# A change to a kernel

A Trainium2 kernel in raw Bass. Each change is traced through the code before it is run; then its result is given, and at the end why.

## The inputs

The reference program's inputs, by name, type and shape:

~~~text
L0_attn_inputs: float32 [8, 512, 128]
L0_attn_wq0: float32 [128, 128]
L0_attn_wq1: float32 [128, 128]
L0_attn_wk0: float32 [128, 128]
L0_attn_wk1: float32 [128, 128]
L0_attn_wv: float32 [128, 128]
L0_attn_wo: float32 [128, 128]
L0_attn_l0: float32 [8]
L0_attn_l1: float32 [8]
L0_attn_l2: float32 [8]
L0_attn_l3: float32 [8]
L0_attn_ln_w: float32 [16, 8]
L0_attn_ln_b: float32 [16, 8]
L0_ffn_gate_w: float32 [128, 4]
L0_ffn_gate_b: float32 [4]
L0_ffn_sw1: float32 [2, 128, 512]
L0_ffn_sb1: float32 [2, 512]
L0_ffn_sw2: float32 [2, 512, 128]
L0_ffn_sb2: float32 [2, 128]
L0_ffn_rw1: float32 [4, 128, 512]
L0_ffn_rb1: float32 [4, 512]
L0_ffn_rw2: float32 [4, 512, 128]
L0_ffn_rb2: float32 [4, 128]
L1_attn_Wq: float32 [128, 128]
L1_attn_bq: float32 [128]
L1_attn_Wk: float32 [128, 128]
L1_attn_bk: float32 [128]
L1_attn_Wv: float32 [128, 128]
L1_attn_bv: float32 [128]
L1_attn_Wo: float32 [128, 128]
L1_attn_bo: float32 [128]
L1_ffn_router_w: float32 [64, 128]
L1_ffn_correction_bias: float32 [64]
L1_ffn_up_w: float32 [64, 128, 64]
L1_ffn_down_w: float32 [64, 64, 128]
L1_ffn_shared_up_w: float32 [128, 256]
L1_ffn_shared_down_w: float32 [256, 128]
L2_attn_ln_w: float32 [128]
L2_attn_ln_b: float32 [128]
L2_attn_Wq: float32 [128, 128]
L2_attn_Wk: float32 [128, 128]
L2_attn_Wv: float32 [128, 256]
L2_attn_conv_q: float32 [128, 4]
L2_attn_conv_k: float32 [128, 4]
L2_attn_conv_v: float32 [256, 4]
L2_attn_Wb: float32 [128, 4]
L2_attn_Wa: float32 [128, 4]
L2_attn_A_log: float32 [4]
L2_attn_dt_bias: float32 [4]
L2_attn_Wg: float32 [128, 256]
L2_attn_norm_w: float32 [64]
L2_attn_Wo: float32 [256, 128]
L2_ffn_gate_w: float32 [128, 8]
L2_ffn_gate_b: float32 [8]
L2_ffn_w1: float32 [8, 128, 512]
L2_ffn_b1: float32 [8, 512]
L2_ffn_w2: float32 [8, 512, 128]
L2_ffn_b2: float32 [8, 128]
L3_attn_Wq: float32 [128, 1024]
L3_attn_Wk: float32 [128, 1024]
L3_attn_Wv: float32 [128, 1024]
L3_attn_Wo: float32 [1024, 128]
L3_attn_bo: float32 [128]
L3_attn_rel_pos_bias: float32 [16, 128]
L3_ffn_w_gate: int32 [384, 128]
L3_ffn_w_up: int32 [384, 128]
L3_ffn_w_down: int32 [128, 384]
~~~

## The kernel

This version passes the check below. Parts that the changes do not touch are left out, as marked.

~~~python
from contextlib import ExitStack, contextmanager
import numpy as np
import concourse.bass as bass
from concourse import mybir
P = 128
D = 128
B, T = 8, 512
NT = B * T // P
QT = T // P
EPS = 1e-5
ALU = mybir.AluOpType
ACT = mybir.ActivationFunctionType
AX = mybir.AxisListType
F32 = mybir.dt.float32
BF16 = mybir.dt.bfloat16
I32 = mybir.dt.int32
class Phase:
    def __init__(self, nc, ctx, name, tail):
        self.nc, self.ctx, self.name, self.sems, self.tail = nc, ctx, name, [], tail
    def sb(self, name, shape, dt=F32):
        return self.ctx.enter_context(self.nc.sbuf_tensor(f"{self.name}_{name}", shape, dt))
    def ps(self, name, shape, dt=F32):
        return self.ctx.enter_context(self.nc.psum_tensor(f"{self.name}_{name}", shape, dt))
    def sem(self, name):
        s = self.ctx.enter_context(self.nc.semaphore(f"{self.name}_{name}"))
        self.sems.append(s)
        return s
@contextmanager
def phase(nc, name):
# ... lines 30 to 41 stand in the diff
    return eng.snap(n * per + plus)
class Chain:
    def __init__(self, eng, sem, per):
        self.eng, self.sem, self.per, self.k = eng, sem, per, 0
    def step(self, n):
        self.base, self.k = scaled(self.eng, n, self.per), 0
    def did(self, ins):
        self.k += 1
        return ins.then_inc(self.sem, 1)
    def wait(self):
        self.eng.wait_ge(self.sem, self.base + self.k)
    def link(self, ins):
        self.did(ins)
        self.wait()
    def over(self):
        assert self.k == self.per, (self.k, self.per)
def norm_phase(nc, R, name, combine, second=None, store=None):
    with phase(nc, name) as p:
        NV = 2 if second else 1
        per = (QT + 1) * NV + (2 if combine else 0)
        ex = p.sb("ex", [P, 2, T])
        xn = p.sb("xn", [P, 2, QT, D])
        xm = p.sb("xm", [P, 2, QT, D])
        stats = p.sb("stats", [P, 2, QT, 6])
        mv = p.sb("mv", [P, 2, QT, 2])
# ... lines 67 to 77 left out
        s_xT = p.sem("xT")
        with nc.Block() as block:
            @block.gpsimd
            def _(pool):
                nc.gpsimd.memset(half[:, :], -0.5).then_inc(s_half, 1)
                pool.wait_ge(s_half, 1)
                with pool.Fori(0, B // 2) as i:
                    for u in range(2):
                        n = i * 2 + u
                        for v in range(NV):
                            pool.wait_ge(s_var, scaled(pool, n, NV, v + 1))
                            nc.gpsimd.tensor_tensor(rs[:, u], ve[:, u], half[:, :], ALU.pow).then_inc(s_rs, 1)
            @block.scalar
            def _(act):
                def body(i, first, last):
# ... lines 93 to 99 left out
                    for u in range(2):
                        n = i * 2 + u
                        for v in range(NV):
# ... lines 103 to 105 left out
                            else:
                                nc.scalar.activation(R.xn2T[:, bass.ds(n * T, T)], pT[:, (v + u * NV) % 2], ACT.Identity,
# ... lines 108 to 182 left out
def project_phase(nc, R, name, wqk, bqk, wv, bv, parts, vtok, qscale=None, mean=None):
    M2 = len(wqk)
    with phase(nc, name) as p:
# ... lines 186 to 195 left out
        s_w = p.sem("w")
# ... lines 197 to 219 left out
        with nc.Block() as block:
            @block.sync
            def _(sp):
# ... lines 223 to 231 left out
                with sp.Fori(0, NBODY) as i:
                    at = At(sp, i)
                    for g in range(2 * M2):
                        u, m = divmod(g, M2)
# ... lines 236 to 329 left out
def attend_phase(nc, R, name, maps, parts, ext, gain, vtok, heads, masks=None, lamb=None, negmax=None):
# ... lines 331 to 338 left out
    IT = UN * QT
    DV = DH + 1
    with phase(nc, name) as p:
# ... lines 342 to 382 left out
        with nc.Block() as block:
# ... lines 384 to 438 left out
            def _(pe):
# ... lines 440 to 442 left out
                def pass1(at, h, r, early):
                    u, (x, j) = h % NB, divmod(r, QT)
# ... lines 445 to 458 left out
                def pass2(at, g, s, early):
                    kt, x = divmod(s, UN)
# ... lines 461 to 516 left out
            def _(act):
                def expo(at, g, s, first):
                    kt, x = divmod(s, UN)
# ... lines 520 to 606 left out
def outproj_phase(nc, R, name, heads, wo, bo=None, ln=None, mask=None):
    with phase(nc, name) as p:
# ... lines 609 to 620 left out
        s_w, s_eps, s_var, s_rs = p.sem("w"), p.sem("eps"), p.sem("var"), p.sem("rs")
# ... lines 622 to 630 left out
        with nc.Block() as block:
            @block.sync
            def _(sp):
                sp.dma_start(w[:, :], wo).then_inc(s_w, 16)
                if bo is not None:
                    sp.dma_start(bt[:, :, :], bo).then_inc(s_w, 16)
                if ln is not None:
                    sp.dma_start(lw[:, 0], ln[0]).then_inc(s_w, 16)
                    sp.dma_start(lw[:, 1], ln[1]).then_inc(s_w, 16)
# ... lines 640 to 724 left out
def lambda_phase(nc, t, lam):
    with phase(nc, "lam") as p:
# ... lines 727 to 731 left out
        with nc.Block() as block:
            @block.sync
            def _(sp):
                for k in range(4):
                    sp.dma_start(l[:, k], t[f"l{k}"].partition_broadcast(P)).then_inc(s_in, 16)
            @block.vector
            def _(dve):
                dve.wait_ge(s_in, 64)
                nc.vector.tensor_tensor(pr[:, :, :], l[:, 0::2], l[:, 1::2], ALU.mult)
                dve.drain()
                nc.vector.reduce_sum(dot[:, :], pr[:, :, :], AX.X).then_inc(s_dot, 1)
                dve.wait_ge(s_e, 1)
                nc.vector.tensor_scalar(e[:, :], e[:, :], 0.8, None, ALU.subtract)
                dve.drain()
                nc.vector.tensor_tensor(lam[:, :], e[:, 0:1], e[:, 1:2], ALU.add)
            @block.scalar
            def _(act):
                act.wait_ge(s_dot, 1)
                nc.scalar.activation(e[:, :], dot[:, :], ACT.Exp).then_inc(s_e, 1)
def layer0_attention(nc, R, t):
    with ExitStack() as ctx:
        keep = lambda name, shape: ctx.enter_context(nc.sbuf_tensor(name, shape, F32))
# ... lines 754 to 758 left out
        project_phase(nc, R, "proj0", [t[k] for k in ("wq0", "wk0", "wq1", "wk1")], t["zero4"], t["wv"], t["zero1"], parts, vtok,
                      qscale=t["qscale0"])
        attend_phase(nc, R, "att0", 2, parts, t["ext0"], t["gain0"], vtok, heads, masks=t["masks"], lamb=lam)
        outproj_phase(nc, R, "out0", heads, t["wo"], ln=(t["ln_w0"], t["ln_b0"]))
def logits_phase(nc, R, name, gw, gb, NE, lg, xT=None):
    xT = R.xnT if xT is None else xT
    with phase(nc, name) as p:
        w = p.sb("w", [P, NE])
        b = p.sb("b", [NE, 1])
        lT = p.sb("lT", [NE, 2, T])
        pl = p.ps("pl", [P, 2, T])
        pt = p.ps("pt", [P, 2, T])
        s_w, s_l, s_lT, s_t, s_lg = p.sem("w"), p.sem("l"), p.sem("lT"), p.sem("t"), p.sem("lg")
        NBODY = B // 2
        with nc.Block() as block:
            @block.sync
            def _(sp):
                sp.dma_start(w[:, :], gw).then_inc(s_w, 16)
                sp.dma_start(b[:, :], gb).then_inc(s_w, 16)
            @block.tensor
            def _(pe):
                pe.wait_ge(s_w, 32)
                def body(i, first, last):
                    at = At(pe, i)
                    for u in range(2):
# ... lines 784 to 789 stand in the diff
                        pe.nop(nofuse=True)
                        for q in range(QT):
                            ins = nc.tensor.transpose(pt[:, u, q * NE:(q + 1) * NE], lT[:, u, q * P:(q + 1) * P], R.ident[:NE, :NE])
                        ins.then_inc(s_t, 1)
                run_bodies(pe, NBODY, body)
            @block.scalar
            def _(act):
                act.wait_ge(s_w, 32)
                def body(i, first, last):
                    at = At(act, i)
                    for u in range(2):
                        act.wait_ge(s_l, at(2, u + 1))
# ... lines 802 to 807 stand in the diff
                run_bodies(act, NBODY, body)
def top2_phase(nc, R, name, lg, NE, lower, wts, normalise, capacity=None, constants=None):
    with phase(nc, name) as p:
        mx = p.sb("mx", [P, NT, 1])
        sm = p.sb("sm", [P, NT, 1])
        pr = p.sb("pr", [P, NT, NE])
        gt = p.sb("gt", [P, NT, NE * NE])
        eq = p.sb("eq", [P, NT, NE * NE])
        lo = p.sb("lo", [P, NE * NE])
        rank = p.sb("rank", [P, NT, NE])
        s_c, s_sub, s_exp, s_sel, s_cnt = p.sem("c"), p.sem("sub"), p.sem("exp"), p.sem("sel"), p.sem("cnt")
        if capacity:
            tri = p.sb("tri", [P, 2, P])
            cnt = p.sb("cnt", [P, NT, NE])
            tot = p.sb("tot", [P, NT, NE])
            run = p.sb("run", [P, NE, NT])
            one = p.sb("one", [P, NT])
            pc = p.ps("pc", [P, 2, T])
        v3 = lambda a: a.rearrange("p t (e f) -> p t e f", e=NE)
        wide = lambda a: a.broadcast_to([P, NT, NE])
        with nc.Block() as block:
            @block.sync
            def _(sp):
                sp.dma_start(lo[:, :], lower).then_inc(s_c, 16)
                if capacity:
                    sp.dma_start(tri[:, 0], constants["upto"]).then_inc(s_c, 16)
                    sp.dma_start(tri[:, 1], constants["ones"]).then_inc(s_c, 16)
            @block.scalar
            def _(act):
                act.wait_ge(s_sub, 1)
                nc.scalar.activation(pr[:, :, :], pr[:, :, :], ACT.Exp).then_inc(s_exp, 1)
            if capacity:
                @block.tensor
                def _(pe):
                    pe.wait_ge(s_c, 48)
                    pe.wait_ge(s_sel, 1)
                    flat = rank[:, :, :].rearrange("p t e -> p (t e)")
                    nc.tensor.matmul(pc[:, 0, :NT * NE], tri[:, 0], flat, start=True, stop=True)
                    nc.tensor.matmul(pc[:, 1, :NT * NE], tri[:, 1], flat, start=True, stop=True).then_inc(s_cnt, 1)
            @block.vector
            def _(dve):
                def then(ins):
                    dve.drain()
                then(nc.vector.reduce_max(mx[:, :, 0], lg[:, :, :], AX.X))
                nc.vector.tensor_tensor(pr[:, :, :], lg[:, :, :], wide(mx[:, :, :]), ALU.subtract).then_inc(s_sub, 1)
# ... lines 853 to 882 left out
                    then(nc.vector.tensor_scalar(cnt[:, :, :], cnt[:, :, :], capacity + 0.5, None, ALU.is_lt))
                    then(nc.vector.tensor_tensor(w, w, cnt[:, :, :], ALU.mult))
def turn_weights_phase(nc, R, name, wts, NE, wT, b2=None):
    with phase(nc, name) as p:
        st = p.sb("st", [P, 2, QT, NE])
        wt = p.sb("wt", [NE, 2, T])
        b = p.sb("b", [NE, D]) if b2 is not None else None
        pt = p.ps("pt", [P, 2, T])
        pf = p.ps("pf", [P, 2, T])
        s_b, s_st, s_t, s_wt, s_f, s_out = p.sem("b"), p.sem("st"), p.sem("t"), p.sem("wt"), p.sem("f"), p.sem("out")
        NBODY = B // 2
        with nc.Block() as block:
            if b2 is not None:
                @block.sync
                def _(sp):
                    sp.dma_start(b[:, :], b2).then_inc(s_b, 16)
            @block.vector
            def _(dve):
                if b2 is None:
                    nc.vector.memset(R.f[:, :, :], 0.0)
                def body(i, first, last):
                    at = At(dve, i)
                    for u in range(2):
                        n = i * 2 + u
                        if not first:
# ... lines 908 to 913 stand in the diff
                            nc.vector.tensor_copy(R.f[:, bass.ds(n * QT, QT), :].rearrange("p q d -> p (q d)"), pf[:, u]).then_inc(s_out, 1)
                run_bodies(dve, NBODY, body)
            @block.scalar
            def _(act):
                def body(i, first, last):
                    at = At(act, i)
                    for u in range(2):
                        act.wait_ge(s_t, at(2, u + 1))
                        if b2 is not None:
                            if not first:
                                act.wait_ge(s_f, at(2, u - 1))
                            nc.scalar.activation(wt[:, u], pt[:NE, u], ACT.Copy).then_inc(s_wt, 1)
                        else:
                            nc.scalar.activation(wT[:NE, bass.ds((i * 2 + u) * T, T)], pt[:NE, u], ACT.Copy).then_inc(s_wt, 1)
                run_bodies(act, NBODY, body)
            @block.tensor
            def _(pe):
                if b2 is not None:
                    pe.wait_ge(s_b, 16)
                def body(i, first, last):
                    at = At(pe, i)
                    for u in range(2):
                        pe.wait_ge(s_st, at(2, u + 1))
                        if not first:
                            pe.wait_ge(s_wt, at(2, u - 1))
# ... lines 939 to 944 stand in the diff
                                pe.wait_ge(s_out, at(2, u - 1))
                            for q in range(QT):
                                ins = nc.tensor.matmul(pf[:, u, q * P:(q + 1) * P], wt[:, u, q * P:(q + 1) * P], b[:, :], start=True, stop=True)
                            ins.then_inc(s_f, 1)
                run_bodies(pe, NBODY, body)
def experts_phase(nc, R, name, NE, w1, b1, w2, wts, U=4):
    with phase(nc, name) as p:
        a1 = p.sb("a1", [P, 2, U, P])
        a2 = p.sb("a2", [P, 2, U, D])
        bb = p.sb("bb", [P, NE, U])
        bs = p.sb("bs", [P, 2, U])
        h = p.sb("h", [P, 2, T])
        ws = p.sb("ws", [P, 2, QT, 1])
        ph = p.ps("ph", [P, 2, T])
        po = p.ps("po", [P, 2, T])
        s_b = p.sem("b")
        s_w = [p.sem("w0"), p.sem("w1")]
        s_bs = p.sem("bs")
        s_up = p.sem("up")
        s_h = p.sem("h")
        s_o = p.sem("o")
        s_f = p.sem("f")
        NBODY = NE // 2
        IT = 2 * B
        with nc.Block() as block:
            @block.sync
            def _(sp):
                sp.dma_start(bb[:, :, :], b1).then_inc(s_b, 16)
                def body(i, first, last):
                    at = At(sp, i)
                    for v in range(2):
                        e = i * 2 + v
                        if not first:
                            sp.wait_ge(s_o, at(IT, B * (v - 1)))
                        sp.dma_start(a1[:, v].rearrange("p u f -> p (u f)"), w1[bass.ds(e, 1), :, :].rearrange("o p f -> (o p) f")).then_inc(s_w[v], 16)
                        sp.dma_start(a2[:, v].rearrange("p u f -> p (u f)"), w2[bass.ds(e, 1), :, :].rearrange("o p f -> (o p) f")).then_inc(s_w[v], 16)
                run_bodies(sp, NBODY, body)
            @block.gpsimd
            def _(pool):
                pool.wait_ge(s_b, 16)
                def body(i, first, last):
                    at = At(pool, i)
                    for v in range(2):
                        if not first:
                            pool.wait_ge(s_h, at(IT * U, B * U * (v - 1)))
                        nc.gpsimd.tensor_copy(bs[:, v], bb[:, bass.ds(i * 2 + v, 1), :].rearrange("p o u -> p (o u)")).then_inc(s_bs, 1)
                run_bodies(pool, NBODY, body)
            @block.tensor
# ... lines 993 to 1001 stand in the diff
                    def down(g, u):
                        v, b = divmod(g, B)
                        if u == 0 and not (first and g < 2):
                            pe.wait_ge(s_f, at(IT, g - 1))
                        pe.wait_ge(s_h, at(IT * U, g * U + u + 1))
                        for q in range(QT):
                            ins = nc.tensor.matmul(po[:, g % 2, q * P:(q + 1) * P], h[:, u % 2, q * P:(q + 1) * P], a2[:, v, u],
# ... lines 1009 to 1023 stand in the diff
                def body(i, first, last):
                    at = At(act, i)
                    for g in range(IT):
                        v = g // B
                        if g % B == 0:
                            act.wait_ge(s_bs, at(2, v + 1))
                        for u in range(U):
                            k = g * U + u
                            act.wait_ge(s_up, at(IT * U, k + 1))
                            nc.scalar.activation(h[:, u % 2], ph[:, u % 2], ACT.Relu, bias=bs[:, v, u:u + 1]).then_inc(s_h, 1)
                run_bodies(act, NBODY, body)
            @block.vector
            def _(dve):
                def body(i, first, last):
                    at = At(dve, i)
                    for g in range(IT):
                        v, b = divmod(g, B)
                        dve.drain()
                        nc.vector.tensor_copy(ws[:, g % 2], wts[:, b * QT:(b + 1) * QT, bass.ds(i * 2 + v, 1)])
                        dve.drain()
                        dve.wait_ge(s_o, at(IT, g + 1))
                        for q in range(QT):
                            ft = R.f[:, b * QT + q]
                            ins = nc.vector.scalar_tensor_tensor(out=ft, in0=po[:, g % 2, q * P:(q + 1) * P], scalar=ws[:, g % 2, q],
                                                                 in1=ft, op0=ALU.mult, op1=ALU.add)
                        ins.then_inc(s_f, 1)
                run_bodies(dve, NBODY, body)
def layer0_gate(nc, R, t):
    with ExitStack() as ctx:
        lg = ctx.enter_context(nc.sbuf_tensor("lg0", [P, NT, 4], F32))
        wts = ctx.enter_context(nc.sbuf_tensor("wts0", [P, NT, 6], F32))
        logits_phase(nc, R, "lg_0", t["gw0"], t["gb0"], 4, lg)
        top2_phase(nc, R, "top0", lg, 4, t["lower4"], wts, False)
        with phase(nc, "half0") as p:
            with nc.Block() as block:
                @block.vector
                def _(dve):
                    nc.vector.memset(wts[:, :, 4:6], 0.5)
        turn_weights_phase(nc, R, "turn0", wts, 6, None, b2=t["b2_0"])
        experts_phase(nc, R, "ex0", 6, t["w1_0"], t["b1_0"], t["w2_0"], wts)
def pick_phase(nc, R, name, negmax, total, count, mask):
    with phase(nc, name) as p:
        N = B * NH
        GONE = -3.0e38
        sp_ = p.sb("sp", [P, QT, N])
# ... lines 1069 to 1073 left out
        s_sp, s_t, s_mk, s_m = p.sem("sp"), p.sem("t"), p.sem("mk"), p.sem("m")
        scale = DH ** -0.5
        with nc.Block() as block:
            @block.vector
            def _(dve):
# ... lines 1079 to 1088 left out
                full, more = divmod(count, 8)
# ... lines 1090 to 1101 left out
            def _(pe):
                pe.wait_ge(s_sp, 1)
                for q in range(QT):
                    ins = nc.tensor.transpose(pT[:, q * P:(q + 1) * P], sp_[:, q], R.ident[:, :])
                ins.then_inc(s_t, 1)
                pe.wait_ge(s_mk, 1)
                for q in range(QT):
                    ins = nc.tensor.transpose(pM[:, q * P:(q + 1) * P], mk[:, q * P:(q + 1) * P], R.ident[:, :])
                ins.then_inc(s_m, 1)
def layer1_attention(nc, R, t):
    with ExitStack() as ctx:
        keep = lambda name, shape: ctx.enter_context(nc.sbuf_tensor(name, shape, F32))
# ... lines 1114 to 1124 left out
def route_phase(nc, R, name, lg, cbias, comb):
    NE, G, M = 64, 8, 8
    CH = 8
    with phase(nc, name) as p:
# ... lines 1129 to 1147 left out
        with nc.Block() as block:
            @block.sync
            def _(sp):
                sp.dma_start(cb[:, :], cbias[0]).then_inc(s_in, 16)
                sp.dma_start(lo[:, :], cbias[1]).then_inc(s_in, 16)
            @block.scalar
            def _(act):
                nc.scalar.activation(sc[:, :, :], lg[:, :, :], ACT.Sigmoid).then_inc(s_sg, 1)
# ... lines 1156 to 1204 left out
def pairs_phase(nc, R, name, NPAIR, w1, w2, sel, cA, cB):
    NC = cB.shape[0]
    with phase(nc, name) as p:
# ... lines 1208 to 1215 left out
        s_w = [p.sem("w0"), p.sem("w1")]
        s_sel = p.sem("sel")
        s_up = p.sem("up")
# ... lines 1219 to 1224 left out
        IT = 2 * B
        with nc.Block() as block:
            @block.sync
            def _(sp):
                def body(i, first, last):
                    at = At(sp, i)
                    for v in range(2):
                        e = i * 2 + v
                        if not first:
                            sp.wait_ge(s_o, at(IT, B * (v - 1)))
                        for k, src in enumerate((w1, w2, sel)):
                            dst = a[:, v, k] if k < 2 else a[:, v, 2:].rearrange("p k f -> p (k f)")
                            sp.dma_start(dst, src[bass.ds(e, 1), :, :].rearrange("o p f -> (o p) f")).then_inc(s_w[v], 16)
                run_bodies(sp, NBODY, body)
# ... lines 1239 to 1259 left out
            def _(pe):
                def body(i, first, last):
                    at = At(pe, i)
                    def up(g, first):
                        v, b = (g // B) % 2, g % B
                        if g % B == 0:
                            pe.wait_ge(s_w[v], at(48, 48 * (g // IT + 1)))
                            pe.wait_ge(s_sel, at(2, g // B + 1))
                        if not (first and g < 2):
                            pe.wait_ge(s_c, at(IT, g - 1))
                        nc.tensor.matmul(ph[:, g % 2], a[:, v, 0], R.xnT[:, b * T:(b + 1) * T], start=True, stop=True)
                        nc.tensor.matmul(pc[:, g % 2], sb_[:, v, 0], cA[:, b * T:(b + 1) * T], start=True, stop=False)
                        nc.tensor.matmul(pc[:, g % 2], sb_[:NC, v, 1], cB[:, b * T:(b + 1) * T], start=False, stop=True).then_inc(s_up, 1)
                    def down(g, first):
                        v = g // B
                        pe.wait_ge(s_h, at(IT, g + 1))
                        if not (first and g < 2):
                            pe.wait_ge(s_f, at(IT, g - 1))
                        for q in range(QT):
                            ins = nc.tensor.matmul(po[:, g % 2, q * P:(q + 1) * P], h[:, g % 2, q * P:(q + 1) * P], a[:, v, 1], start=True, stop=True)
                        ins.then_inc(s_o, 1)
                    if first:
                        up(0, True)
                        up(1, True)
                    for g in range(IT):
                        if not (last and g + 2 >= IT):
                            up(g + 2, first)
                        down(g, first)
                run_bodies(pe, NBODY, body)
            @block.scalar
            def _(act):
                def body(i, first, last):
                    at = At(act, i)
                    for g in range(IT):
                        act.wait_ge(s_up, at(IT, g + 1))
                        if not (first and g < 2):
                            act.wait_ge(s_h, at(IT, g - 1))
                        nc.scalar.activation(r[:, g % 2], ph[:, g % 2], ACT.Relu).then_inc(s_r, 1)
                run_bodies(act, NBODY, body)
# ... lines 1299 to 1320 left out
def layer1_gate(nc, R, t):
    with ExitStack() as ctx:
        keep = lambda name, shape: ctx.enter_context(nc.sbuf_tensor(name, shape, F32))
        lg = keep("lg1", [P, NT, 64])
# ... lines 1325 to 1330 left out
        logits_phase(nc, R, "lg_1", t["rw1"], t["rb1"], 64, lg)
        route_phase(nc, R, "route", lg, (t["cbias"], t["lower8"]), comb)
        with phase(nc, "one1") as p:
            with nc.Block() as block:
# ... lines 1335 to 1350 left out
def layer2_gate(nc, R, t):
    with ExitStack() as ctx:
        lg = ctx.enter_context(nc.sbuf_tensor("lg2", [P, NT, 8], F32))
        wts = ctx.enter_context(nc.sbuf_tensor("wts2", [P, NT, 8], F32))
        logits_phase(nc, R, "lg_2", t["gw2"], t["gb2"], 8, lg)
        top2_phase(nc, R, "top2", lg, 8, t["lower8"], wts, True, capacity=int(1.25 * B * T / 8), constants=t)
        turn_weights_phase(nc, R, "turn2", wts, 8, None, b2=t["b2_2"])
        experts_phase(nc, R, "ex2", 8, t["w1_2"], t["b1_2"], t["w2_2"], wts)
def layer3_gate(nc, R, t):
    U = 3
    with phase(nc, "glu") as p:
        wi = p.sb("wi", [P, 3, U, P], I32)
        w = p.sb("w", [P, 3, U, P])
# ... lines 1364 to 1368 left out
        s_in, s_w, s_up, s_g, s_h, s_d, s_o, s_f = (p.sem(k) for k in ("in", "w", "up", "g", "h", "d", "o", "f"))
        NBODY = B // 2
        IT = 2 * U
        with nc.Block() as block:
            @block.sync
            def _(sp):
                sp.dma_start(wi[:, :, :, :].rearrange("p k u f -> p (k u f)"), t["w3"]).then_inc(s_in, 16)
            @block.scalar
            def _(act):
                def body(i, first, last):
                    at = At(act, i)
                    for k in range(IT):
                        act.wait_ge(s_up, at(IT, k + 1))
                        if not (first and k < 2):
                            act.wait_ge(s_h, at(IT, k - 1))
                        nc.scalar.activation(g[:, k % 2], pg[:, k % 2], ACT.Silu).then_inc(s_g, 1)
                run_bodies(act, NBODY, body)
            @block.tensor
            def _(pe):
                pe.wait_ge(s_w, 1)
                def body(i, first, last):
                    at = At(pe, i)
                    def up(k, first):
                        v, u = divmod(k, U)
                        xb = R.xnT[:, bass.ds((i * 2 + v) * T, T)]
                        if not (first and k < 2):
                            pe.wait_ge(s_h, at(IT, k - 1))
                        nc.tensor.matmul(pg[:, k % 2], w[:, 0, u], xb, start=True, stop=True)
                        nc.tensor.matmul(pu[:, k % 2], w[:, 1, u], xb, start=True, stop=True).then_inc(s_up, 1)
                    def down(k, first):
                        v, u = divmod(k, U)
                        if u == 0 and not first:
                            pe.wait_ge(s_f, at(2, v - 1))
                        pe.wait_ge(s_h, at(IT, k + 1))
                        for q in range(QT):
                            ins = nc.tensor.matmul(po[:, v, q * P:(q + 1) * P], h[:, k % 2, q * P:(q + 1) * P], w[:, 2, u],
                                                   start=(u == 0 and q == 0), stop=(u == U - 1), skip_group_check=True)
                        ins.then_inc(s_d, 1)
                    if first:
                        up(0, True)
                    for k in range(IT):
                        if not (last and k + 1 >= IT):
                            up(k + 1, first)
                        down(k, first)
                run_bodies(pe, NBODY, body)
            @block.vector
            def _(dve):
# ... lines 1416 to 1418 left out
                def body(i, first, last):
# ... lines 1420 to 1427 left out
                    for k in range(IT):
                        if not (last and k + 1 >= IT):
                            hidden(k + 1, first)
                        v, u = divmod(k, U)
                        if u == U - 1:
# ... lines 1433 to 1437 left out
def layer3_attention(nc, R, t):
# ... lines 1439 to 1443 left out
    with phase(nc, "att3") as p:
# ... lines 1445 to 1469 left out
        s_w = [p.sem("w0"), p.sem("w1")]
# ... lines 1471 to 1488 left out
        with nc.Block() as block:
# ... lines 1490 to 1506 left out
            def _(pool):
                nc.gpsimd.memset(q2[:, :, :, :], 0.0).then_inc(s_z, 1)
                pool.wait_ge(s_c, 32)
                def body(i, first, last):
                    at = At(pool, i)
                    for u in range(2):
                        if not first:
                            pool.wait_ge(s_mx, at(ROWS, IR * (u - 1)))
                        nc.gpsimd.tensor_copy(bias[:, u], allbias[:, bass.ds(i % 4 * 2 + u, 1), :].rearrange("p o f -> p (o f)")).then_inc(s_b, 1)
                run_bodies(pool, COUNT, body)
            @block.tensor
            def _(pe):
# ... lines 1519 to 1573 left out
                def body(i, first, last):
# ... lines 1575 to 1582 left out
                    for r in range(ROWS):
                        m, rr = divmod(r, IR)
# ... lines 1585 to 1600 left out
            def _(act):
# ... lines 1602 to 1633 left out
                def body(i, first, last):
# ... lines 1635 to 1642 left out
                    for r in range(ROWS):
                        m, rr = divmod(r, IR)
# ... lines 1645 to 1656 left out
            def _(dve):
# ... lines 1658 to 1691 left out
                def body(i, first, last):
# ... lines 1693 to 1696 left out
                    for r in range(ROWS):
                        m, rr = divmod(r, IR)
# ... lines 1699 to 1708 left out
H2, HK, HV, C = 4, 32, 64, 32
NC2 = T // C
HALF = B // 2
def decay_phase(nc, R, name, lg, ab, a_log):
    with phase(nc, name) as p:
        W4 = [P, NT, H2]
        z, az, e, s, s2, q = (p.sb(k, W4) for k in ("z", "az", "e", "s", "s2", "q"))
        al = p.sb("al", [P, H2])
        s_c, s_al, s_e, s_az, s_g = (p.sem(k) for k in ("c", "al", "e", "az", "g"))
        with nc.Block() as block:
            @block.sync
            def _(sp):
                sp.dma_start(al[:, :], a_log).then_inc(s_c, 16)
            @block.scalar
            def _(act):
                nc.scalar.activation(ab[:, :, 0], lg[:, :, :H2], ACT.Sigmoid)
                act.wait_ge(s_c, 16)
                nc.scalar.activation(al[:, :], al[:, :], ACT.Exp).then_inc(s_al, 1)
                act.wait_ge(s_az, 1)
                nc.scalar.activation(e[:, :, :], az[:, :, :], ACT.Exp, scale=-1.0).then_inc(s_e, 1)
                act.wait_ge(s_g, 1)
                nc.scalar.activation(ab[:, :, 1], q[:, :, :], ACT.Exp, scale=-1.0)
            @block.vector
            def _(dve):
                def then(ins):
                    dve.drain()
                then(nc.vector.tensor_copy(z[:, :, :], lg[:, :, H2:]))
# ... lines 1736 to 1751 left out
def conv_phase(nc, R, name, w, taps, q, k, v):
    PAD = 3
    with phase(nc, name) as p:
# ... lines 1755 to 1761 left out
        s_w, s_mm, s_raw, s_conv, s_silu, s_turn, s_v = (p.sem(n) for n in ("w", "mm", "raw", "conv", "silu", "turn", "v"))
        IT = 8
        with nc.Block() as block:
            @block.sync
            def _(sp):
                sp.dma_start(ws[:, :, :], w).then_inc(s_w, 16)
                sp.dma_start(ts[:, :, :], taps).then_inc(s_w, 16)
            @block.tensor
            def _(pe):
                pe.wait_ge(s_w, 32)
                def body(i, first, last):
                    at = At(pe, i)
                    for g in range(IT):
                        u, m = divmod(g, 4)
                        if not (first and g < 2):
                            pe.wait_ge(s_raw, at(IT, g - 1))
                        nc.tensor.matmul(ps[:, g % 2], ws[:, m], R.xn2T[:, bass.ds((i + u * HALF) * T, T)], start=True, stop=True).then_inc(s_mm, 1)
                run_bodies(pe, HALF, body)
            @block.scalar
            def _(act):
# ... lines 1782 to 1786 left out
                def silu(at, i, g, first):
                    u, m = divmod(g, 4)
# ... lines 1789 to 1806 left out
            def _(dve):
# ... lines 1808 to 1821 left out
                def turn(at, g, back, first):
                    u, m = divmod(g, 4)
# ... lines 1824 to 1840 left out
            def _(pool):
                def body(i, first, last):
                    at = At(pool, i)
                    for u in range(2):
                        for m in range(2):
                            pool.wait_ge(s_turn, at(4, 2 * u + m + 1))
                            dst = v[u][:, bass.ds(i * (NC2 * HV // D), NC2 * HV // D), :].rearrange("p n (c d) -> p (n c) d", d=HV)
                            nc.gpsimd.tensor_copy(dst[:, :, m * 32:(m + 1) * 32], vt[:, m].rearrange("p (c i) -> p c i", i=C)).then_inc(s_v, 1)
                run_bodies(pool, HALF, body)
def unit_phase(nc, R, name, q, k, hblk):
    with phase(nc, name) as p:
# ... lines 1852 to 1857 left out
        with nc.Block() as block:
            @block.sync
            def _(sp):
                sp.dma_start(ones[:, :], hblk).then_inc(s_c, 16)
# ... lines 1862 to 1874 left out
            def _(pe):
                pe.wait_ge(s_c, 16)
                def body(i, first, last):
                    at = At(pe, i)
                    for m in range(2):
                        pe.wait_ge(s_sq, at(2, m + 1))
                        if not first:
                            pe.wait_ge(s_rt, at(2, m - 1))
                        nc.tensor.matmul(ps[:, m], ones[:, :], sq[:, m], start=True, stop=True).then_inc(s_ss, 1)
                run_bodies(pe, B, body)
            @block.scalar
            def _(act):
                act.wait_ge(s_eps, 1)
                def body(i, first, last):
                    at = At(act, i)
                    for m in range(2):
                        act.wait_ge(s_ss, at(2, m + 1))
                        if not first:
                            act.wait_ge(s_un, at(2, m - 1))
                        nc.scalar.activation(rt[:, m], ps[:, m], ACT.Sqrt, bias=eps[:, m:m + 1], scale=1.0 if m else float(HK)).then_inc(s_rt, 1)
                run_bodies(act, B, body)
# ... lines 1896 to 1907 left out
def chunks_phase(nc, R, name, ab, q, k, kd, inv, at_, last_g, tiles):
    LV = (2, 4, 8, 16)
    with phase(nc, name) as p:
# ... lines 1911 to 1936 left out
        def blocks(dst, lhs, rhs):
            for c in range(NC2):
                for h in range(H2):
# ... lines 1940 to 1942 left out
        with nc.Block() as block:
            @block.sync
            def _(sp):
                sp.dma_start(cs[:, :, :], tiles).then_inc(s_c, 16)
# ... lines 1947 to 1995 left out
            def _(dve):
# ... lines 1997 to 2001 left out
                def repeat(at, i, u, first):
                    if not first:
                        dve.wait_ge(s_row, at(2, u - 1))
                    src = ab[:, bass.ds((i * 2 + u) * QT, QT), :, :]
                    for m in range(2):
                        for h in range(H2):
# ... lines 2008 to 2054 left out
def recur_phase(nc, R, name, q, k, kd, inv, at_, last_g, v):
    with phase(nc, name) as p:
# ... lines 2057 to 2061 left out
        U = p.sb("U", [P, 2, HALF, HV])
# ... lines 2063 to 2069 left out
        s_A, s_R, s_U, s_Uc, s_Sd, s_S, s_O, s_Oc = (p.sem(n) for n in ("A", "R", "U", "Uc", "Sd", "S", "O", "Oc"))
        IT = 4
# ... lines 2072 to 2076 left out
        with nc.Block() as block:
            @block.gpsimd
            def _(pool):
                def body(i, first, last):
                    at = At(pool, i)
                    for n in range(IT):
                        cc, g = divmod(n, 2)
# ... lines 2084 to 2090 left out
            def _(pe):
                def small(dst, lhs, rhs):
                    pe.nop(nofuse=True)
                    for b in range(HALF):
                        for h in range(H2):
# ... lines 2096 to 2098 left out
                def body(i, first, last):
# ... lines 2100 to 2102 left out
                    for cc in range(2):
# ... lines 2104 to 2115 left out
                        for g in range(2):
                            n = cc * 2 + g
                            pe.wait_ge(s_Uc, at(IT, n + 1))
                            small(w4(pS[:, g]), st[:, n, 2], U[:, g]).then_inc(s_Sd, 1)
                        for g in range(2):
# ... lines 2121 to 2124 left out
                            for b in range(HALF):
                                for h in range(H2):
                                    r = slice(h * 32, h * 32 + 32)
                                    nc.tensor.matmul(w4(pO[:, g])[r, b], st[r, n, 1, b], S[r, g, cc, b], start=True, stop=False)
                                    ins = nc.tensor.matmul(w4(pO[:, g])[r, b], st[r, n, 4, b], U[r, g, b], start=False, stop=True)
# ... lines 2130 to 2132 left out
            def _(act):
                def fix(at, i, n, first, ahead):
                    cc, g = divmod(n % IT, 2)
# ... lines 2136 to 2140 left out
                def body(i, first, last):
# ... lines 2142 to 2145 left out
                    for cc in range(2):
                        for g in range(2):
# ... lines 2148 to 2151 left out
                            nc.scalar.activation(U[:, g], w4(pU[:, g]), ACT.Copy).then_inc(s_Uc, 1)
# ... lines 2153 to 2187 left out
def output2_phase(nc, R, name, o, wg, nw, wo, xn, y_all):
    with phase(nc, name) as p:
# ... lines 2190 to 2201 left out
        py = p.ps("py", [P, 2, T])
        s_w, s_eps, s_g, s_sg, s_ss, s_rt, s_gt, s_y, s_o = (p.sem(n) for n in ("w", "eps", "g", "sg", "ss", "rt", "gt", "y", "o"))
        s_x = [p.sem("x0"), p.sem("x1")]
        with nc.Block() as block:
# ... lines 2206 to 2218 left out
            def _(pe):
                pe.wait_ge(s_w, 48)
                def gates(at, i, u, first, back=0):
                    if not first:
                        pe.wait_ge(s_sg, at(2, u - 1))
                    for m in range(2):
                        ins = nc.tensor.matmul(pg[:, u * 2 + m], wgs[:, m], R.xn2T[:, bass.ds((i + u * HALF) * T, T)], start=True, stop=True)
# ... lines 2226 to 2276 left out
                        dve.drain()
                        dve.wait_ge(s_sg, at(2, u + 1))
                        if not first:
                            dve.wait_ge(s_y, at(2, u - 1))
                        for m in range(2):
                            ins = V.scalar_tensor_tensor(out=gt[:, u, m], in0=ot[:, m], scalar=nws[:, m:m + 1], in1=sg[:, u, m], op0=ALU.mult, op1=ALU.mult)
                        ins.then_inc(s_gt, 1)
                        dve.drain()
                    for u in range(2):
                        dve.wait_ge(s_y, at(2, u + 1))
                        dve.wait_ge(s_x[u], at(16, 16))
                        V.tensor_tensor(y_all[:, bass.ds((i + u * HALF) * T, T)], py[:, u], xr[:, u].rearrange("p q d -> p (q d)"), ALU.add).then_inc(s_o, 1)
                run_bodies(dve, HALF, body)
def layer2_attention(nc, R, t):
    with ExitStack() as ctx:
        keep = lambda name, shape: ctx.enter_context(nc.sbuf_tensor(name, shape, F32))
        park = {n: nc.dram_tensor(f"park_{n}", (P, NT, D), F32).ap() for n in "xsf"}
        lg = keep("lg2a", [P, NT, 2 * H2])
        ab = keep("ab", [P, NT, 2, H2])
        last_g = keep("last_g", [P, B, NC2])
        kd, inv, at_ = keep("kd", [P, B * T]), keep("inv", [P, B * T]), keep("at", [P, B * T])
        with phase(nc, "park") as p:
            s_out = p.sem("out")
            with nc.Block() as block:
                @block.sync
# ... lines 2302 to 2310 stand in the diff
        conv_phase(nc, R, "conv", t["w2a"], t["taps"], q, k, v)
        unit_phase(nc, R, "unit", q, k, t["hblk"])
        chunks_phase(nc, R, "chunks", ab, q, k, kd, inv, at_, last_g, t["tiles2"])
        recur_phase(nc, R, "recur", q, k, kd, inv, at_, last_g, v)
        output2_phase(nc, R, "out2", v, t["wg2"], t["nw2"], t["wo2"], park["s"], q)
        with phase(nc, "unpark") as p:
            s_in = p.sem("in")
            with nc.Block() as block:
                @block.sync
                def _(sp):
                    for n in "xf":
                        sp.dma_start({"x": R.x, "f": R.f}[n][:, :, :], park[n]).then_inc(s_in, 16)
                    sp.wait_ge(s_in, 32)
                @block.vector
                def _(dve):
                    nc.vector.tensor_copy(R.s[:, :, :].rearrange("p n d -> p (n d)"), q)
def layer0(nc, R, t, before):
    norm_phase(nc, R, "norm0", before)
    layer0_attention(nc, R, t)
    layer0_gate(nc, R, t)
def layer1(nc, R, t, before):
    norm_phase(nc, R, "norm1", before)
    layer1_attention(nc, R, t)
    layer1_gate(nc, R, t)
def layer2(nc, R, t, before):
    with ExitStack() as ctx:
        R.xn2T = ctx.enter_context(nc.sbuf_tensor("xn2T", [P, B * T], F32))
        wb = ctx.enter_context(nc.sbuf_tensor("ln2", [P, 2], F32))
        with phase(nc, "ln2w") as p:
            s_w = p.sem("w")
            with nc.Block() as block:
                @block.sync
                def _(sp):
                    sp.dma_start(wb[:, :], t["ln2"]).then_inc(s_w, 16)
                    sp.wait_ge(s_w, 16)
# ... lines 2346 to 2353 left out
def layout(inp):
# ... lines 2355 to 2377 left out
        e, _, ff = w1.shape
# ... lines 2379 to 2393 left out
    up = inp["L1_ffn_up_w"].reshape(32, 2, P, 64).transpose(0, 2, 1, 3).reshape(32, P, P)
    t["up1"] = np.concatenate([up, inp["L1_ffn_shared_up_w"].reshape(P, 2, P).transpose(1, 0, 2)])
# ... lines 2396 to 2407 left out
    g, u, dn = (inp[f"L3_ffn_w_{k}"] for k in ("gate", "up", "down"))
# ... lines 2409 to 2415 left out
    t["wba"] = f(np.concatenate([inp["L2_attn_Wb"], inp["L2_attn_Wa"]], 1))
    t["bba"] = np.concatenate([np.zeros(H2, np.float32), inp["L2_attn_dt_bias"]])[:, None]
    t["alog"] = rows(inp["L2_attn_A_log"][None], H2)
    t["ln2"] = f(np.stack([inp["L2_attn_ln_w"], inp["L2_attn_ln_b"]], 1))
    order = np.arange(H2 * HV).reshape(H2, 2, 32).transpose(1, 0, 2)
# ... lines 2421 to 2423 left out
    t["hblk"] = np.kron(np.eye(H2, dtype=np.float32), np.ones((32, 32), np.float32))
    t["wg2"] = f(blocks(inp["L2_attn_Wg"]))
    t["nw2"] = f(np.tile(inp["L2_attn_norm_w"].reshape(2, 1, 32), (1, H2, 1)).reshape(2, P).T)
# ... lines 2427 to 2430 left out
    t["tiles2"] = f(np.tile(np.stack(consts, 1).astype(np.float32), (H2, 1, 1)))
# ... lines 2432 to 2434 left out
def program(nc, t, out, layers=(0, 1, 2, 3), dbg=None):
    with ExitStack() as ctx:
        R = Resident()
        def keep(name, shape, dt=F32):
            return ctx.enter_context(nc.sbuf_tensor(name, shape, dt))
        R.x = keep("x", [P, NT, D])
        R.xnT = keep("xnT", [P, B * T])
        R.s = keep("s", [P, NT, D])
        R.f = keep("f", [P, NT, D])
        R.ident = keep("ident", [P, P])
# ... lines 2445 to 2449 left out
def load_phase(nc, R, t):
    with phase(nc, "load") as p:
        s_in = p.sem("in")
        with nc.Block() as block:
            @block.sync
            def _(sp):
                xs = t["x"].rearrange("b (q p) d -> p (b q) d", p=P)
                for h in range(4):
                    sp.dma_start(R.x[:, h * 8:(h + 1) * 8, :], xs[:, h * 8:(h + 1) * 8, :]).then_inc(s_in, 16)
                sp.dma_start(R.ident[:, :], t["ident"]).then_inc(s_in, 16)
                sp.wait_ge(s_in, 80)
def final_phase(nc, R, out):
    with phase(nc, "final") as p:
# ... lines 2463 to 2465 left out
        with nc.Block() as block:
            @block.scalar
            def _(act):
                for n in range(B):
                    if n >= 2:
                        act.wait_ge(s_dve, 2 * (n - 1))
                    nc.scalar.activation(ex[:, n % 2], R.f[:, n * QT:(n + 1) * QT, :].rearrange("p a d -> p (a d)"),
                                         ACT.Silu).then_inc(s_exp, 1)
            @block.vector
            def _(dve):
                c = Chain(dve, s_dve, 2)
                for n in range(B):
                    c.step(n)
                    e = ex[:, n % 2]
                    s, x = (a[:, n * QT:(n + 1) * QT, :].rearrange("p a d -> p (a d)") for a in (R.s, R.x))
                    dve.wait_ge(s_exp, n + 1)
                    c.link(nc.vector.tensor_tensor(e, e, s, ALU.mult))
                    c.did(nc.vector.tensor_tensor(x, e, x, ALU.add))
            @block.sync
            def _(sp):
                for n in range(B):
                    sp.wait_ge(s_dve, 2 * (n + 1))
                    sp.dma_start(od[:, n * QT:(n + 1) * QT, :], R.x[:, n * QT:(n + 1) * QT, :]).then_inc(s_out, 16)
                sp.wait_ge(s_out, 16 * B)
# ... lines 2490 to 2504 left out
~~~

## The check

Each version is built for the chip and then run in the instruction-level simulator with its race detector on. The run must end, and the outputs must be finite and agree with the reference within bounds. A version can fail by a data race, a semaphore race, a deadlock, NaN or inf, wrong values, a read of memory that it has not written, or a refusal by the build. The simulator fills memory that was never written with NaN and refuses most reads of bytes that still belong to an earlier tile. The race detector takes semaphore waits and drains, with what follows from them, as order. Queue order serves between TensorE's matmuls and transposes, except in the row-tile case below; on another engine it does not order a compute instruction's write after an earlier compute instruction's read, whatever the distance. It also counts as data races, when nothing orders them, two engines on one PSUM bank and 32-partition quadrant, reads included; two matmuls from different row tiles of one tiling mode into one bank and quadrant; and two Pool instructions in which different Q7 cores both read or both write the same 16 partitions, the cores being counted from each operand's start partition. A wait on an engine's compute instruction covers its earlier compute instructions. Most reads of SBUF or PSUM bytes last written under another tensor's name are refused, padding included.

## Change 1, to the kernel above

~~~diff
--- before.py
+++ after.py
@@ -30,12 +30,14 @@
     with ExitStack() as ctx:
         p = Phase(nc, ctx, name, None)
         yield p
-        nums = [s.num for s in p.sems]
+        nums = sorted(s.num for s in p.sems)
         if nums:
             with nc.Block() as block:
                 @block.gpsimd
                 def _(pool):
-                    pool.sem_clear(range(min(nums), max(nums) + 1))
+                    starts = [n for n in nums if n - 1 not in nums]
+                    for a in starts:
+                        pool.sem_clear(range(a, next(n for n in range(a, a + len(nums) + 1) if n not in nums)))
 def scaled(eng, n, per, plus=0):
     if isinstance(n, int):
         return n * per + plus
@@ -784,6 +786,7 @@
                         if not first:
                             pe.wait_ge(s_lT, at(2, u - 1))
                         nc.tensor.matmul(pl[:NE, u], w[:, :], xT[:, bass.ds((i * 2 + u) * T, T)], start=True, stop=True).then_inc(s_l, 1)
+                    for u in range(2):
                         pe.wait_ge(s_lT, at(2, u + 1))
                         if not first:
                             pe.wait_ge(s_lg, at(2, u - 1))
@@ -802,6 +805,7 @@
                         if not first:
                             act.wait_ge(s_t, at(2, u - 1))
                         nc.scalar.activation(lT[:, u], pl[:NE, u], ACT.Identity, bias=b[:, :]).then_inc(s_lT, 1)
+                    for u in range(2):
                         act.wait_ge(s_t, at(2, u + 1))
                         nc.scalar.activation(lg[:, bass.ds((i * 2 + u) * QT, QT), :],
                                              pt[:, u, :QT * NE].rearrange("p (q e) -> p q e", e=NE), ACT.Copy).then_inc(s_lg, 1)
@@ -908,6 +912,8 @@
                             dve.wait_ge(s_t, at(2, u - 1))
                         dve.nop(nofuse=True)
                         nc.vector.tensor_copy(st[:, u], wts[:, bass.ds(n * QT, QT), :]).then_inc(s_st, 1)
+                    for u in range(2):
+                        n = i * 2 + u
                         if b2 is not None:
                             dve.wait_ge(s_f, at(2, u + 1))
                             dve.nop(nofuse=True)
@@ -939,6 +945,7 @@
                         for q in range(QT):
                             ins = nc.tensor.transpose(pt[:NE, u, q * P:(q + 1) * P], st[:, u, q], R.ident[:, :])
                         ins.then_inc(s_t, 1)
+                    for u in range(2):
                         if b2 is not None:
                             pe.wait_ge(s_wt, at(2, u + 1))
                             if not first:
@@ -993,9 +1000,11 @@
             def _(pe):
                 def body(i, first, last):
                     at = At(pe, i)
-                    def up(g, u):
-                        v, b = divmod(g, B)
-                        k = g * U + u
+                    def up(k):
+                        g, u = divmod(k, U)
+                        v, b = g // B % 2, g % B
+                        if k % (B * U) == 0:
+                            pe.wait_ge(s_w[v], at(32, 32 * (g // IT + 1)))
                         if not (first and k < 2):
                             pe.wait_ge(s_h, at(IT * U, k - 1))
                         nc.tensor.matmul(ph[:, u % 2], a1[:, v, u], R.xnT[:, b * T:(b + 1) * T], start=True, stop=True).then_inc(s_up, 1)
@@ -1009,15 +1018,12 @@
                                                    start=(u == 0 and q == 0), stop=(u == U - 1), skip_group_check=True)
                         if u == U - 1:
                             ins.then_inc(s_o, 1)
-                    for g in range(IT):
-                        v = g // B
-                        if g % B == 0:
-                            pe.wait_ge(s_w[v], at(32, 32))
-                        up(g, 0)
-                        for u in range(U):
-                            if u + 1 < U:
-                                up(g, u + 1)
-                            down(g, u)
+                    if first:
+                        up(0)
+                    for k in range(IT * U):
+                        if not (last and k + 1 >= IT * U):
+                            up(k + 1)
+                        down(*divmod(k, U))
                 run_bodies(pe, NBODY, body)
             @block.scalar
             def _(act):
@@ -2302,9 +2308,12 @@
                 def _(sp):
                     for n in "xsf":
                         sp.dma_start(park[n], {"x": R.x, "s": R.s, "f": R.f}[n][:, :, :]).then_inc(s_out, 16)
+            logits_phase(nc, R, "lg_2a", t["wba"], t["bba"], 2 * H2, lg, xT=R.xn2T)
+            decay_phase(nc, R, "decay", lg, ab, t["alog"])
+            with nc.Block() as block:
+                @block.sync
+                def _(sp):
                     sp.wait_ge(s_out, 48)
-        logits_phase(nc, R, "lg_2a", t["wba"], t["bba"], 2 * H2, lg, xT=R.xn2T)
-        decay_phase(nc, R, "decay", lg, ab, t["alog"])
         q = R.xnT[:, :]
         k = R.f[:, :, :].rearrange("p n d -> p (n d)")
         v = (R.x, R.s)
~~~

### Trace

1. The hunks, in order.
- H1, `phase`: `nums` is sorted, and `sem_clear` runs once per contiguous run of the phase's own numbers instead of over min..max.
- H2, `logits_phase` PE: the `u` loop is split into two matmuls (`pl`, `s_l`, `s_lT`), then two transpose groups (`pt`, `lT`, `s_t`, `s_lg`).
- H3, `logits_phase` ACT: split into two Identity ops into `lT`, then two Copy ops into `lg`.
- H4, `turn_weights_phase` DVE: split into two copies into `st`, then two copies into `R.f`; `n` is recomputed.
- H5, `turn_weights_phase` PE: split into transposes into `pt`, then matmuls into `pf`.
- H6, `experts_phase`: `up` takes the flat index `k`; the `s_w[v]` wait moves into it.
- H7, `experts_phase`: `up(k + 1)` runs ahead of `down`, across groups and bodies.
- H8, `layer2_attention`: `logits_phase` and `decay_phase` move inside phase `park`; the wait `s_out >= 48` moves to a later block.

`At` and `run_bodies` are left out. Their use in `pairs_phase` reads as `at(per, plus) = i*per + plus`.

2. H1. For nums {5..9}: starts = [5], the first absent number in range(5, 11) is 10, and the clear covers 5..9 as before. A run holds at most len(nums) numbers, so `next` always finds one. For `park`, nums is the single `s_out`, cleared in the block after the one holding `sp.wait_ge(s_out, 48)`.

3. H2/H3, counters with n = 2i+u. PE matmul n waits `s_lT >= n-1`: Identity n-2 has finished reading bank `pl[:, u]`. Transposes n wait `s_lT >= n+1` (lT written) and `s_lg >= n-1` (Copy n-2 has left `pt[:, u]`). ACT Identity n waits `s_l >= n+1` and `s_t >= n-1`, so the transposes n-2 have read `lT[:, u]`. Copy n waits `s_t >= n+1`.
Body 0: matmuls 0, 1 give s_l = 2; Identity 0, 1 give s_lT = 2; transposes give s_t = 2; copies give s_lg = 2. Body 1: matmul 2 needs s_lT >= 1, matmul 3 needs 2, Identity 2 needs s_t >= 1, transposes 2 need s_lT >= 3 and s_lg >= 1. Body 3 ends with all at 8. Is there a cycle? Every wait names an instruction earlier in its own engine's list than anything that depends on it. Banks: each `[P, T]` fp32 slice is 2048 bytes, one bank, so matmul 1 in `pl[:, 1]` beside Identity 0 on `pl[:, 0]` uses different banks.

4. H4/H5. DVE `st` copy n waits `s_t >= n-1`. PE transposes n wait `s_st >= n+1` and `s_wt >= n-1`. ACT, unchanged, waits `s_t >= n+1` and `s_f >= n-1` before writing `wt[:, u]`. PE matmuls n wait `s_wt >= n+1` and `s_out >= n-1`. DVE copy-out waits `s_f >= n+1`.
Body 1: DVE st 2, 3 need s_t >= 1, 2, from body 0. PE transposes 2, 3 need s_wt >= 1, 2. ACT 2 needs s_t >= 3 and s_f >= 1; ACT 3 needs s_f >= 2, both from body 0's matmuls. Matmuls 2 need s_out >= 1, issued on DVE before st 2. The second loop sets `n = i * 2 + u` afresh, so copy-out 0 lands at rows `ds(0, 4)`, not at those of u = 1. Neighbouring DVE copies touch different tiles, or different slices of one.

5. H6/H7 indices, with U = 4, B = 8, IT = 16, IT*U = 64. PE order: up0, up1, down0, up2, down1, ..., up64, down63. At k = 32: g = 8, v = 1, b = 0, wait `s_w[1] >= 32i+32`. At k = 64 (not last): g = 16, v = 0, b = 0, u = 0, wait `s_w[0] >= 32i+64`, the loads of expert 2(i+1). The next body begins with up(1). Body 0 gets `up(0)` under `first` with `s_w[0] >= 32`; the last body omits up(64). Ups per body: 65 first, 64 middle, 63 last, totalling 64·NBODY, equal to ACT's count. Since U is even, `u % 2` equals `k % 2`.

6. Does up(64) deadlock on the weight load? SP loads slot 0 for body i+1 after `sp.wait_ge(s_o, at(IT, B * (v - 1)))` = 16(i+1) - 8 = 16i+8, raised by down of g = 7, u = 3 (k = 31), long before up(64). SP's earlier load, slot 1 of body i, waits s_o >= 16i, from down63 of body i-1. PE order there: up64 of body i-1 waits for slot 0 of body i, which SP issues before the slot 1 load, so down63 follows and releases it. up(32) waits for slot 1 of the same body, needing only s_o >= 16i. No cycle forms.

7. Overwrite of `a1`/`a2`. Slot 0 readers are up k <= 31 and down k <= 31; up31 precedes down31, whose increment covers earlier PE instructions. up64 reads the new contents after its wait. Slot 1 readers end at down63 (s_o = 16i+16), the value SP waits for. down32 reads `a2[:, 1]` after up32's wait of the full 32 counts, and down0 of the next body follows up64's wait. Could `s_w[0] >= 32i+64` be met by other increments? The next pair on `s_w[0]` needs s_o >= 16i+24, which lies behind up64.

8. `ph` and `h`. up k waits `s_h >= k-1`: Relu k-2 has left `ph[:, k%2]`. Relu k overwrites `h[:, k%2]`, last read by down k-2, and waits only `s_up >= k+1`. In PE order down k-2 precedes up k (up(k-1), down(k-2), up(k)), so the wait on up k covers it. The Trainium skill, "TensorE: Matmul & The Clock Gate", states that matmuls start and end in program order. At the group edge, Relu 4 needs up4, which follows down2. Relu 64 also waits `s_bs`; Pool's copy to `bs[:, 0]` waits s_h >= 64i+32, already met. down63 needs s_h >= 64i+64, which up64 does not block: Relu 63 needs only up63. `po` keeps `s_f >= g-1` and its flags; up's `start=True` hits the `ph` banks only.

9. H8. Three DMAs read `R.x`, `R.s`, `R.f` while the inner phases run. `logits_phase` reads `R.xn2T` and `R.ident`, and writes `lg` and its own tiles. The printed part of `decay_phase` touches `lg`, `ab` and its own tiles; lines 1736 to 1751 are left out. The writers into `R.x`, `R.s`, `R.f` start at `conv_phase`, after `sp.wait_ge(s_out, 48)`. `s_out` stays held in the outer `ExitStack`, so inner semaphores take other numbers, and H1 restricts each inner clear to those numbers even where they straddle `s_out`. The wait of 48 equals 3×16, the full sum, which no partial set of increments meets. The inner loads use `s_w` and `s_c`. How a block's end treats a DMA still in flight is builder behaviour; the Trainium skill does not say.

10. Weighing. Each split keeps its waits with slots and counts matching. The riskiest new access is up(64) reading `a1[:, 0, 0]` of the next expert, closed by `pe.wait_ge(s_w[v], at(32, 32 * (g // IT + 1)))`; next is the park DMAs in flight across inner clears, closed by the per-run clear and the wait for 48. The printed lines show no fault, and the version is expected to pass.

Verdict before the run: it passes the check (chance of passing: 85 in 100).

### Result

The version passed the check.

## Why change 1 passed

A near version deadlocked:

~~~text
DeadlockException: Deadlock detected!
simulate(): machine quiescent with 5 timeline(s) still parked — deadlock:
  The program has branches, so an instruction said to be still to come may never run.
  Core 0: SP is stuck at I-19089 (UnconditionalBranch): park_out (Sem125) is 0 and must be >= 48. Everything found on this core that adds to it has run; SP I-18810 (DMACopy, kernel.py:2308) is the last in program order.
[cut]
~~~

From that version to this one:

~~~diff
--- before.py
+++ after.py
@@ -31,10 +31,12 @@
         p = Phase(nc, ctx, name, None)
         yield p
-        nums = [s.num for s in p.sems]
+        nums = sorted(s.num for s in p.sems)
         if nums:
             with nc.Block() as block:
                 @block.gpsimd
                 def _(pool):
-                    pool.sem_clear(range(min(nums), max(nums) + 1))
+                    starts = [n for n in nums if n - 1 not in nums]
+                    for a in starts:
+                        pool.sem_clear(range(a, next(n for n in range(a, a + len(nums) + 1) if n not in nums)))
 def scaled(eng, n, per, plus=0):
     if isinstance(n, int):
~~~

The place most likely to break was the nesting of `logits_phase` and `decay_phase` inside phase `park`. `s_out` must keep its count from the three park DMAs (3×16 = 48) until `sp.wait_ge(s_out, 48)`, which now comes after two inner phases have each cleared their semaphores.

The deciding rule comes from the code. The old `pool.sem_clear(range(min(nums), max(nums) + 1))` zeroes every number between a phase's lowest and highest, its own or not. That was safe in the original kernel because the printed phases did not nest: `park` waited for 48 in the block that issued its DMAs and ended before `logits_phase` began. The new code starts from `starts = [n for n in nums if n - 1 not in nums]` and clears only contiguous runs of the phase's own numbers.

The near version differs only there. Its message reads "park_out (Sem125) is 0 and must be >= 48. Everything found on this core that adds to it has run". All three DMAs had posted their increments and the count was gone, so a clear erased it. Likely the numbers of `lg_2a` or `decay` lie on both sides of 125; the message names neither the phase nor the clearing instruction. On the chip the same erased count would leave SP waiting (not run).

The trace in hindsight. Step 9 decided it, with step 2: the per-run clear spares `s_out` even where inner numbers straddle it. Step 10 ranked up(64) as the riskiest access and the park DMAs second; the near version deadlocked at the second. The result shows, for the simulator only, that leaving the park DMAs unwaited across a block's end raised no fault here; it does not settle step 9's open doubt, how a block's end treats a DMA still in flight. Steps 3 to 8 rested on an inferred `at(per, plus)`, since `At` and `run_bodies` are left out. Step 9 rested on the unprinted part of `decay_phase` and on how semaphore numbers are handed out.

To carry over. When a change nests one phase inside another that still holds a semaphore with a pending wait, check every clear the inner phases issue. A clear over a min-to-max range can cover the outer semaphore's number and erase its count.
